# Row picking for the chosen tiles: x split into two float32r parts, float32r one-hot operands, and a new scratch layout over probs_t, work and row_gain

A Trainium2 kernel in raw Bass, reviewed for correctness before it was run.

## The reference

~~~python
import numpy as np
import jax
import jax.numpy as jnp
def _softmax(x, axis=-1):
    return jax.nn.softmax(x, axis=axis)
def _gelu(x):
    return jax.nn.gelu(x, approximate=True)
def _silu(x):
    return jax.nn.silu(x)
def _sigmoid(x):
    return jax.nn.sigmoid(x)
def _layernorm(x, axis=-1, eps=1e-05):
    m = jnp.mean(x, axis=axis, keepdims=True)
    v = jnp.var(x, axis=axis, keepdims=True)
    return (x - m) / jnp.sqrt(v + eps)
def _scatter_add(tgt, idx, src, axis=0):
    return tgt.at[idx].add(src)
def _segment_sum(src, seg, n):
    return jax.ops.segment_sum(src, seg, n)
kernel_name = 'mk_adj_resnorm_d4_adj_r2_6f4469'
def setup_inputs(seed: int=0):
    np.random.seed(seed)
    _w = jnp.asarray
    def _rec_inputs():
        import jax
        import jax.numpy as jnp
        _gk = jax.random.key(seed)
        x = -0.0005146 + 1 * jax.random.normal(jax.random.fold_in(_gk, 1), (8, 1024, 128), jnp.float32)
        _a = jax.random.bernoulli(jax.random.fold_in(_gk, 2), 0.015625, (8, 1024, 1024))
        adj = _a.astype(jnp.int32)
        return (x, adj)
    x, adj = _rec_inputs()
    def _L0_gnn_setup():
        import jax, jax.numpy as jnp
        import numpy as np
        B, N, C, OUT, S = (4, 1024, 128, 128, 25)
        DENSITY = 0.008
        key = jax.random.key(seed)
        kA, kX, kW = jax.random.split(key, 3)
        A = jax.random.bernoulli(kA, DENSITY, (B, N, N)).astype(jnp.int32)
        X = jax.random.normal(kX, (B, N, C), dtype=jnp.float32)
        W = jax.random.normal(kW, (2 * C, OUT), dtype=jnp.float32) * np.float32(1.0 / np.sqrt(2 * C))
        b = jnp.zeros((OUT,), dtype=jnp.float32)
        return {'A': A, 'X': X, 'W': W, 'b': b}
    _L0_gnn_all = _L0_gnn_setup()
    _L0_gnn_in = {k: v for k, v in _L0_gnn_all.items() if k in ('W', 'b')}
    del _L0_gnn_all
    def _L1_gnn_setup():
        import jax, jax.numpy as jnp
        import numpy as np
        ALPHA = 0.2
        SCALE_ATT = 1.0
        NEG_MASK = -9000000000000000.0
        key = jax.random.key(seed)
        k1, k2, k3, k4 = jax.random.split(key, 4)
        B, N, Din, Dout = (32, 512, 128, 128)
        h = jax.random.normal(k1, (B, N, Din), dtype=jnp.float32)
        adj = jax.random.randint(k2, (B, N, N), 0, 2, dtype=jnp.int32)
        W = jax.random.normal(k3, (Dout, Din), dtype=jnp.float32) * (1.0 / np.sqrt(Din))
        b = jnp.zeros((Dout,), dtype=jnp.float32)
        a = jax.random.normal(k4, (2 * Dout,), dtype=jnp.float32) * 0.1
        return {'h': h, 'adj': adj, 'W': W, 'b': b, 'a': a}
    _L1_gnn_all = _L1_gnn_setup()
    _L1_gnn_in = {k: v for k, v in _L1_gnn_all.items() if k in ('W', 'b', 'a')}
    del _L1_gnn_all
    def _L2_gnn_setup():
        import jax, jax.numpy as jnp
        import numpy as np
        ALPHA = 0.2
        NEG_BIG = -9000000000000000.0
        key = jax.random.key(seed)
        k1, k2, k3, k4 = jax.random.split(key, 4)
        B, N, Fin, Fout = (16, 512, 128, 128)
        h = jax.random.normal(k1, (B, N, Fin), dtype=jnp.float32)
        adj = jax.random.randint(k2, (B, N, N), 0, 2, dtype=jnp.int32)
        def xavier(k, shape, gain=1.414):
            fan_in, fan_out = (shape[0], shape[1])
            bound = gain * np.sqrt(6.0 / (fan_in + fan_out))
            return jax.random.uniform(k, shape, jnp.float32, -bound, bound)
        W = xavier(k3, (Fin, Fout))
        a = xavier(k4, (2 * Fout, 1))
        return {'h': h, 'adj': adj, 'W': W, 'a': a}
    _L2_gnn_all = _L2_gnn_setup()
    _L2_gnn_in = {k: v for k, v in _L2_gnn_all.items() if k in ('W', 'a')}
    del _L2_gnn_all
    def _L3_gnn_setup():
        import jax, jax.numpy as jnp
        import numpy as np
        B, N, H = (64, 512, 128)
        NEG = -1000.0
        key = jax.random.key(seed)
        k = jax.random.split(key, 6)
        s = 1.0 / np.sqrt(H).astype(np.float32)
        return {'inputs': jax.random.normal(k[0], (B, N, H), dtype=jnp.float32), 'dep_adjs': jax.random.randint(k[1], (B, N, N), 0, 2, dtype=jnp.int32), 'att_W': jax.random.normal(k[2], (H, H), dtype=jnp.float32) * s, 'W0': jax.random.normal(k[3], (H, H), dtype=jnp.float32) * s, 'b0': jnp.zeros((H,), dtype=jnp.float32), 'W1': jax.random.normal(k[4], (H, H), dtype=jnp.float32) * s, 'b1': jnp.zeros((H,), dtype=jnp.float32)}
    _L3_gnn_all = _L3_gnn_setup()
    _L3_gnn_in = {k: v for k, v in _L3_gnn_all.items() if k in ('att_W', 'W0', 'b0', 'W1', 'b1')}
    del _L3_gnn_all
    return {'x': x, 'adj': adj, 'L0_gnn_W': _L0_gnn_in['W'], 'L0_gnn_b': _L0_gnn_in['b'], 'L1_gnn_W': _L1_gnn_in['W'], 'L1_gnn_b': _L1_gnn_in['b'], 'L1_gnn_a': _L1_gnn_in['a'], 'L2_gnn_W': _L2_gnn_in['W'], 'L2_gnn_a': _L2_gnn_in['a'], 'L3_gnn_att_W': _L3_gnn_in['att_W'], 'L3_gnn_W0': _L3_gnn_in['W0'], 'L3_gnn_b0': _L3_gnn_in['b0'], 'L3_gnn_W1': _L3_gnn_in['W1'], 'L3_gnn_b1': _L3_gnn_in['b1']}
def reference(x, adj, L0_gnn_W, L0_gnn_b, L1_gnn_W, L1_gnn_b, L1_gnn_a, L2_gnn_W, L2_gnn_a, L3_gnn_att_W, L3_gnn_W0, L3_gnn_b0, L3_gnn_W1, L3_gnn_b1):
    import jax
    import jax.numpy as jnp
    def _L0_gnn_ref(A, X, W, b):
        import jax, jax.numpy as jnp
        import numpy as np
        B, N, C, OUT, S = (4, 1024, 128, 128, 25)
        DENSITY = 0.008
        mask = A != 0
        neg_inf = jnp.float32(-jnp.inf)
        pri = -jnp.arange(N, dtype=jnp.float32)
        scores = jnp.where(mask, pri, neg_inf)
        vals, idx = jax.lax.top_k(scores, S)
        valid = vals > neg_inf
        feats = jax.vmap(lambda x, i: x[i])(X, idx)
        feats = jnp.where(valid[..., None], feats, neg_inf)
        agg = feats.max(axis=2)
        degree = mask.sum(axis=-1)
        agg = jnp.where((degree <= S)[..., None], jnp.maximum(agg, 0.0), agg)
        h = jnp.concatenate([X, agg], axis=-1)
        out = jax.nn.relu(jnp.einsum('bnf,fo->bno', h, W) + b)
        return out
    def _L1_gnn_ref(h, adj, W, b, a):
        import jax, jax.numpy as jnp
        import numpy as np
        ALPHA = 0.2
        SCALE_ATT = 1.0
        NEG_MASK = -9000000000000000.0
        z = jnp.einsum('bnd,od->bno', h, W) + b
        Dout = z.shape[-1]
        a1, a2 = (a[:Dout], a[Dout:])
        s1 = jnp.einsum('bnd,d->bn', z, a1)
        s2 = jnp.einsum('bnd,d->bn', z, a2)
        e = jax.nn.leaky_relu(s1[:, :, None] + s2[:, None, :], negative_slope=ALPHA)
        e = jnp.where(adj > 0, e, NEG_MASK) * SCALE_ATT
        attention = jax.nn.softmax(e, axis=-1)
        h_prime = jnp.einsum('bij,bjd->bid', attention, z)
        return jax.nn.elu(h_prime)
    def _L2_gnn_ref(h, adj, W, a):
        import jax, jax.numpy as jnp
        import numpy as np
        ALPHA = 0.2
        NEG_BIG = -9000000000000000.0
        Fout = W.shape[1]
        Wh = jnp.einsum('bnf,fo->bno', h, W)
        a1, a2 = (a[:Fout, 0], a[Fout:, 0])
        f1 = Wh @ a1
        f2 = Wh @ a2
        e = jax.nn.leaky_relu(f1[:, :, None] + f2[:, None, :], negative_slope=ALPHA)
        attention = jnp.where(adj > 0, e, jnp.float32(NEG_BIG))
        attention = jax.nn.softmax(attention, axis=2)
        h_prime = jnp.einsum('bij,bjo->bio', attention, Wh)
        return jax.nn.elu(h_prime)
    def _L3_gnn_ref(inputs, dep_adjs, att_W, W0, b0, W1, b1):
        import jax, jax.numpy as jnp
        import numpy as np
        B, N, H = (64, 512, 128)
        NEG = -1000.0
        mask = jnp.where(dep_adjs == 1, 0.0, NEG).astype(inputs.dtype)
        q = jnp.einsum('bnh,hk->bnk', inputs, att_W)
        score = jnp.einsum('bnk,bmk->bnm', q, inputs) / jnp.sqrt(jnp.asarray(H, inputs.dtype))
        att_adjs = jax.nn.softmax(score + mask, axis=-1)
        x = inputs
        for W, b in ((W0, b0), (W1, b1)):
            xw = jnp.einsum('bnh,hk->bnk', x, W) + b
            x = jnp.tanh(jnp.einsum('bnm,bmk->bnk', att_adjs, xw))
        return x
    x = _layernorm(x + _L0_gnn_ref(adj, x, L0_gnn_W, L0_gnn_b), axis=-1)
    x = _layernorm(x + _L1_gnn_ref(x, adj, L1_gnn_W, L1_gnn_b, L1_gnn_a), axis=-1)
    x = _layernorm(x + _L2_gnn_ref(x, adj, L2_gnn_W, L2_gnn_a), axis=-1)
    x = _layernorm(x + _L3_gnn_ref(x, adj, L3_gnn_att_W, L3_gnn_W0, L3_gnn_b0, L3_gnn_W1, L3_gnn_b1), axis=-1)
    return x
_drawn_inputs = setup_inputs
def setup_inputs(seed=0):
    import zlib
    import numpy as np
    out = dict(_drawn_inputs(seed))
    spreads = {'L0_gnn_b': (0.0, 0.1),
     'L1_gnn_b': (0.0, 0.1),
     'L3_gnn_b0': (0.0, 0.1),
     'L3_gnn_b1': (0.0, 0.1)}
    factors = {}
    for name, (base, spread) in spreads.items():
        noise = np.random.default_rng([zlib.crc32(name.encode()), seed]).standard_normal(out[name].shape)
        drawn = base * np.exp(spread * noise) if base else spread * noise
        out[name] = jnp.asarray(drawn.astype(out[name].dtype))
    for name, factor in factors.items():
        out[name] = (out[name] * factor).astype(out[name].dtype)
    return out
~~~

## The kernel before

This version passed the check below.

Parts that the change does not touch are left out, as marked.

~~~python
import concourse.bass as bass
from concourse import mybir
from contextlib import ExitStack
F32 = mybir.dt.float32
BF16 = mybir.dt.bfloat16
F16 = mybir.dt.float16
I32 = mybir.dt.int32
U32 = mybir.dt.uint32
U8 = mybir.dt.uint8
ALU = mybir.AluOpType
ACT = mybir.ActivationFunctionType
AX = mybir.AxisListType
P = 128
SAMPLES = 25
NEG_SLOPE = 0.2
EPS = 1e-5
GROUP = 4
TOP = 32
PARTS = 3
HALF = 4
RING = 4
LOWEST = -3.0e38
CHOSEN = (2, 3)
PICK = 4
PICKS = -(-SAMPLES // PICK)
RSQRT_GUESS = float(0x5f3759df)
class Signal:
    def __init__(self, ctx, nc, name, per, unit=1, ahead=0):
        self.sem = ctx.enter_context(nc.semaphore(name))
        self.per, self.unit, self.ahead = per, unit, ahead
    def at(self, b, k):
        return b * (self.per * self.unit) + (k + self.ahead) * self.unit
    def raised_by(self, instruction):
        return instruction.then_inc(self.sem, self.unit)
class Steps:
    def __init__(self, eng):
        self.settle = eng.drain
    def done(self, instruction):
        pass
    def link(self, instruction):
        self.settle()
FEED = {0: (1, 2), 1: (1, 3), 2: (2, 0), 3: (2, 1)}
SIDE = {"layer 0": [("keys", 1, 1)],
        "gat 1": [("members", 1, 1)],
        "gat 1 heads": [("keys", 1, 2)],
        "gat 2": [("members", 1, 2)],
        "gat 2 heads": [("keys", 1, 3), ("pool", 1, 0)],
        "attention": [("members", 1, 3), ("pool", 1, 1)],
        "steps": [("pool", 1, 2), ("keys", 2, 0), ("members", 2, 0), ("pool", 1, 3), ("pool", 1, 4),
                  ("pool", 1, 5)],
        "end": [("pool", 1, 6), ("pool", 1, 7)]}
def exists(b, ahead, graphs, in_loop):
    return in_loop or b + ahead < graphs
def build_graph_layers(nc, x, adj, w0, b0, w1, b1, a1, w2, a2, watt, w3a, b3a, w3b, b3b, out):
    B, N, C = x.shape
    T = N // P
    PAIRS = T // 2
    G = N // GROUP
    GP = P // GROUP
    LOOPED = B - 2
    assert C == P and T % RING == 0 and LOOPED % 2 == 0
    x_rows = x.rearrange("b n c -> (b n) c")
    x_tiles = x.rearrange("b (t p) c -> b p t c", p=P)
    out_tiles = out.rearrange("b (t p) c -> b p t c", p=P)
    adj_tiles = adj.rearrange("b (t p) m -> b t p m", p=P)
    with ExitStack() as ctx:
        def sb(name, shape, dt=F32):
            return ctx.enter_context(nc.sbuf_tensor(name, shape, dt))
        def ps(name, shape, dt=F32):
            return ctx.enter_context(nc.psum_tensor(name, shape, dt))
        def signal(name, per, unit=1, ahead=0):
            return Signal(ctx, nc, name, per, unit, ahead)
        ident = sb("ident", [P, P])
        ident_bf = sb("ident_bf", [P, P], BF16)
        ones = sb("ones", [P, P])
        pack_w = sb("pack_w", [P, GP], BF16)
        group_key = sb("group_key", [P, G])
        w0_sb = sb("w0_sb", [P, 2, P])
        bias_in = sb("bias_in", [PARTS, 4, 1, P])
        bias_parts = sb("bias_parts", [PARTS, 4, 1, P], BF16)
        ones_bf = sb("ones_bf", [PARTS, P], BF16)
        gat_w = [sb(f"gat_w{l}", [P, P]) for l in range(2)]
        gat_wt = [sb(f"gat_wt{l}", [P, P]) for l in range(2)]
        gat_a = [sb(f"gat_a{l}", [P, 2]) for l in range(2)]
        gat_srow = [sb(f"gat_srow{l}", [P, 2, P]) for l in range(2)]
        b1_row = sb("b1_row", [1, P])
        b1_col = sb("b1_col", [P, 1])
        score_bias = sb("score_bias", [P, 2])
        neg_score_bias = sb("neg_score_bias", [P, 2])
        watt_sb = sb("watt_sb", [P, P])
        w3_sb = [sb(f"w3_sb{l}", [P, P]) for l in range(2)]
        node_id_i = sb("node_id_i", [P, T], I32)
        node_id = sb("node_id", [P, T])
        ident_h = sb("ident_h", [P, P], F16)
        list_h = sb("list_h", [P, SAMPLES], F16)
        adj_in = sb("adj_in", [P, 2, N], I32)
        adj_bf = sb("adj_bf", [P, 2, N], BF16)
        adj_u8 = [sb(f"adj_u8{i}", [P, T, N], U8) for i in range(2)]
        adj_t = [sb(f"adj_t{i}", [P, T, N], BF16) for i in range(2)]
        degree = [sb(f"degree{i}", [P, T]) for i in range(2)]
        isolated = [sb(f"isolated{i}", [P, T]) for i in range(2)]
        connected = [sb(f"connected{i}", [P, T]) for i in range(2)]
        pool_floor = [sb(f"pool_floor{i}", [P, T]) for i in range(2)]
        keys = sb("keys", [P, 2, G])
        top_keys = sb("top_keys", [P, 2, TOP])
        top_int = sb("top_int", [P, 2, TOP], I32)
        top_base = sb("top_base", [P, 2, TOP], I32)
        top_bit = sb("top_bit", [P, GROUP, 2, TOP], I32)
        members = sb("members", [P, 2, GROUP, TOP])
        top_members = sb("top_members", [P, 2, TOP])
        missing = sb("missing", [P, 2, SAMPLES])
        row_base = sb("row_base", [P, 1])
        row_f = sb("row_f", [P, 2, SAMPLES])
        rows = sb("rows", [P, T, SAMPLES], U32)
        gathered = sb("gathered", [P, RING, SAMPLES * C])
        pooled = sb("pooled", [P, T, C])
        xs = [sb(f"xs{i}", [P, T, C]) for i in range(2)]
        xt = sb("xt", [P, N])
        row_gain = sb("row_gain", [P, N])
        queries = row_gain
        work = sb("work", [P, 3, N])
        relu_part = work[:, 0, :].rearrange("p (t c) -> p t c", t=T)
        exp_part = work[:, 1, :].rearrange("p (t c) -> p t c", t=T)
        probs_t = sb("probs_t", [P, T, N])
        pooled_t = probs_t[:, 0, :]
        x_parts = [probs_t[:, i, 0:N // 2].bitcast(BF16) for i in range(PARTS)]
        x_rest = probs_t[:, 3, :]
        id_row = [probs_t[:, i, N // 2:N // 2 + PICK * P // 2].bitcast(F16) for i in range(2)]
        best_t = probs_t[:, 2, N // 2:N // 2 + P]
        pick_max = probs_t[:, 3, 0:PICKS * P].rearrange("p (g n) -> p g n", g=PICKS)
        one_hot = [[probs_t[:, 4 + 2 * i + j // 4, j % 4 * 256:j % 4 * 256 + 256].bitcast(BF16) for j in range(T)]
                   for i in range(2)]
        bias_rest = work[0:PARTS, 2, 0:4 * P].rearrange("p (b a c) -> p b a c", b=4, a=1)
        bias_part = work[0:PARTS, 2, 4 * P:6 * P].bitcast(BF16).rearrange("p (b a c) -> p b a c", b=4, a=1)
        gat_arep = [work[:, 0, l * 2 * P:(l + 1) * 2 * P].rearrange("p (h c) -> p h c", h=2) for l in range(2)]
        b1_rep = work[:, 1, 0:P]
        group_key_i = row_gain[:, 0:G].bitcast(I32)
        values = sb("values", [P, T, C + 1])
        head = xt[:, :].rearrange("p (t c) -> p t c", t=T)
        iso_row = sb("iso_row", [1, N])
        x_sum = sb("x_sum", [P, 2])
        value_sum = sb("value_sum", [1, C + 1])
        n_nodes = sb("n_nodes", [1, 1])
        top_score = sb("top_score", [P, 2])
        recip_diag = sb("recip_diag", [P, 2, P])
        neg_top = sb("neg_top", [P, 1])
        crest = sb("crest", [P, 1])
        row_shift = sb("row_shift", [P, 1])
        col_shift = sb("col_shift", [P, 1])
        col_gap = sb("col_gap", [P, T])
        col_gain = sb("col_gain", [P, T])
        recip = sb("recip", [P, T])
        neg_max = sb("neg_max", [P, T])
        row_sum = sb("row_sum", [P, T])
        stats = sb("stats", [P, T, 6])
        moments = sb("moments", [P, T, 2])
        rstd = sb("rstd", [P, T])
        spread = sb("spread", [P, T])
        guess = sb("guess", [P, T], I32)
        error = sb("error", [P, T])
        offset = sb("offset", [P, T])
        turn = ps("turn", [P, T, P], BF16)
        packed = ps("packed", [P, 2, G])
        big = ps("big", [P, 4 * 512])
        side = ps("side", [P, N])
        low, high = big[:, 0:N], big[:, N:2 * N]
        low_t = low.rearrange("p (t c) -> p t c", t=T)
        high_t = high.rearrange("p (t c) -> p t c", t=T)
        heads = big[:, :].rearrange("p (t c) -> p t c", t=T)
        side_t = side[:, :].rearrange("p (t c) -> p t c", t=T)
# ... lines 171 to 173 left out
        x_split = ctx.enter_context(nc.semaphore("x_split"))
# ... lines 175 to 182 left out
        weights = ctx.enter_context(nc.semaphore("weights"))
        consts = ctx.enter_context(nc.semaphore("consts"))
        reps_ready = ctx.enter_context(nc.semaphore("reps_ready"))
        setup_psum = ctx.enter_context(nc.semaphore("setup_psum"))
        setup_done = ctx.enter_context(nc.semaphore("setup_done"))
# ... lines 188 to 198 left out
        gathers_begun = ctx.enter_context(nc.semaphore("gathers_begun"))
# ... lines 200 to 239 left out
        N_CONST = 8 + GROUP
        loads = [(w0_sb[:, :, :], w0.rearrange("(h p) o -> p h o", p=P)),
# ... lines 242 to 246 left out
                 (watt_sb[:, :], watt), (w3_sb[0][:, :], w3a), (w3_sb[1][:, :], w3b),
                 ] + [(bias_in[:, i, :, :], bias.rearrange("(a b c) -> a b c", a=1, b=1).to_broadcast([PARTS, 1, P]))
                      for i, bias in enumerate((b0, b1, b3a, b3b))]
        WEIGHTS_IN = 16 * len(loads)
        @block.sync
        def _(sp):
            def load_adj(b, t):
                if not (isinstance(b, int) and b == 0 and t < 2):
                    sp.wait_ge(adj_narrowed.sem, adj_narrowed.at(b, t - 1))
                adj_loaded[t % 2].raised_by(sp.dma_start(adj_in[:, t % 2, :], adj_tiles[b, t]))
# ... lines 257 to 323 left out
        def _(act):
# ... lines 325 to 335 left out
            def take_turned(b, slot, t):
                act.wait_ge(adj_turned.sem, adj_turned.at(b, t + 1))
                adj_t_ready.raised_by(nc.scalar.copy(adj_t[slot][:, :, t * P:(t + 1) * P], turn[:, :, :]))
            def feed(b, slot, layer, part, in_loop):
                ahead, pair = FEED[layer]
                if exists(b, ahead, B, in_loop):
# ... lines 342 to 448 left out
            for pair in range(3):
                first_feed(0, pair)
            act.wait_ge(setup_psum, 1)
            for l in range(2):
                nc.scalar.copy(gat_wt[l][:, :], side[:, l * P:(l + 1) * P])
# ... lines 454 to 456 left out
            nc.scalar.mul(neg_score_bias[:, 1:2], side[:, 256:257], 0.0).then_inc(setup_done, 1)
            act.wait_ge(setup_psum, 2)
            for l in range(2):
                last = nc.scalar.copy(gat_srow[l][:, :, :], high[:, l * 2 * P:(l + 1) * 2 * P].rearrange(
# ... lines 461 to 483 left out
        def _(pe):
# ... lines 485 to 527 left out
            def gat(b, slot, layer, in_loop):
# ... lines 529 to 562 left out
                for j in range(T):
                    pe.wait_ge(gat_probs.sem, gat_probs.at(b, l * T + j + 1))
                    for t in range(T):
                        last = nc.tensor.matmul(heads[:, t, 0:C + 1], probs_t[:, j, t * P:(t + 1) * P],
                                                values[:, j, :], start=False, stop=(j == T - 1),
                                                skip_group_check=True)
                        if j == T - 1 and t % 2 == 1:
                            gat_heads.raised_by(last)
                feed(b, slot, layer, in_loop)
            def graph(b, slot, in_loop):
                pe.wait_ge(x_loaded[slot].sem, x_loaded[slot].at(b, 2 - slot))
                if not (isinstance(b, int) and b == 0):
                    pe.wait_ge(att_tanh.sem, att_tanh.at(b, 0))
                turn_x(b, slot, 0)
# ... lines 577 to 610 left out
                def first_step(h, tiles):
                    for m in tiles:
                        last = nc.tensor.matmul(low[:, halves[h]], values[:, m, 0:C], probs_t[:, m, halves[h]],
                                                start=(m == 0), stop=(m == T - 1))
                    return last
                for t in range(T + 2):
# ... lines 617 to 627 left out
                    if t >= 2:
# ... lines 629 to 631 left out
                        for m in range(T):
                            last = nc.tensor.matmul(side_t[:, m, :], work[:, (t - 2) % 3, m * P:(m + 1) * P],
                                                    recip_diag[:, t % 2, :], start=True, stop=True)
                        att_turned.raised_by(last)
# ... lines 636 to 643 left out
                for t in range(T):
                    for m in range(T):
                        last = nc.tensor.matmul(low_t[:, t, :], probs_t[:, m, t * P:(t + 1) * P], values[:, m, 0:C],
                                                start=(m == 0), stop=(m == T - 1))
                    if t % HALF == HALF - 1:
                        att_heads.raised_by(last)
                feed(b, slot, 3, in_loop)
            pe.wait_ge(consts, N_CONST)
            pe.wait_ge(setup_done, 1)
            for pair in range(3):
                feed_pair(0, 0, pair)
            pe.wait_ge(weights, WEIGHTS_IN)
            pe.wait_ge(reps_ready, 1)
            for l in range(2):
                nc.tensor.transpose(side[:, l * P:(l + 1) * P], gat_w[l][:, :], ident[:, :])
            for h in range(2):
                last = nc.tensor.matmul(side[:, 256:257], b1_rep, gat_a[0][:, h:h + 1],
                                        start=(h == 0), stop=(h == 1))
            last.then_inc(setup_psum, 1)
            pe.wait_ge(setup_done, 2)
            for l in range(2):
                w = gat_w[0] if l == 0 else gat_wt[1]
                for h in range(2):
                    last = nc.tensor.matmul(high[:, (2 * l + h) * P:(2 * l + h + 1) * P], w[:, :],
                                            gat_arep[l][:, h, :], start=True, stop=True)
            last.then_inc(setup_psum, 1)
            pe.wait_ge(setup_done, 3)
            def pick_rows(i):
                def spread_ids(g):
                    if i or g >= 2:
                        pe.wait_ge(ids_ready.sem, ids_ready.at(i, g - 1))
                    for k in range(PICK * g, min(PICK * g + PICK, SAMPLES)):
                        last = nc.tensor.matmul(id_psum[(i + g) % 2][:, k % PICK * P:(k % PICK + 1) * P],
                                                list_h[:, k:k + 1].to_broadcast([P, P]), ident_h[:, :],
                                                start=True, stop=True)
                    ids_spread.raised_by(last)
                pe.wait_ge(list_ready.sem, list_ready.at(i, 1))
                spread_ids(0)
                spread_ids(1)
                for g in range(PICKS):
                    w = min(PICK, SAMPLES - PICK * g) * P
                    pe.wait_ge(one_hot_ready.sem, one_hot_ready.at(i, g + 1))
                    if i or g >= 2:
                        pe.wait_ge(pick_maxed.sem, pick_maxed.at(i, g - 1))
                    for j in range(T):
                        for part in range(PARTS):
                            last = nc.tensor.matmul(picked[(i + g) % 2][:, 0:w], x_parts[part][:, j * P:(j + 1) * P],
                                                    one_hot[(i + g) % 2][j][:, 0:w],
                                                    start=(j == 0 and part == 0),
                                                    stop=(j == T - 1 and part == PARTS - 1))
                    picked_ready.raised_by(last)
                    if g + 2 < PICKS:
                        spread_ids(g + 2)
                pe.wait_ge(best_ready.sem, best_ready.at(i, 1))
                best_turned.raised_by(nc.tensor.transpose(side[:, 0:P], best_t, ident[:, :]))
            feed_pair(0, 0, 3)
            pe.wait_ge(x_split, 1)
            for i in range(len(CHOSEN)):
                pick_rows(i)
                feed_pair(1, 1, i)
            pe.wait_ge(rows_pooled.sem, rows_pooled.at(0, CHOSEN[-1] + 1))
            with pe.Fori(0, LOOPED // 2) as two:
                graph(two * 2, 0, True)
                graph(two * 2 + 1, 1, True)
            for b in range(LOOPED, B):
                graph(b, b % 2, False)
        @block.vector
        def _(dve):
            steps = Steps(dve)
            done, settle, link = steps.done, steps.settle, steps.link
            def bc(ap, shape):
                return ap.to_broadcast(shape)
            def top_32(dst, src):
                for k in range(0, TOP, 8):
                    if k:
                        for i in range(2):
                            done(nc.vector.match_replace(out=src[i], in_to_replace=dst[:, i, k - 8:k],
                                                         in_values=src[i], imm_value=0.0))
                        settle()
                    for i in range(2):
                        done(nc.vector.max(dst[:, i, k:k + 8], src[i]))
                    settle()
            def find_keys(b, slot, pair):
                two = slice(2 * pair, 2 * pair + 2)
                dve.wait_ge(packed_ready.sem, packed_ready.at(b, pair + 1))
                nc.vector.tensor_scalar(isolated[slot][:, two], degree[slot][:, two], 0.0, None, ALU.is_equal)
                nc.vector.tensor_scalar(connected[slot][:, two], degree[slot][:, two], 0.0, None, ALU.is_gt)
                nc.vector.tensor_scalar(pool_floor[slot][:, two], degree[slot][:, two], float(SAMPLES), LOWEST,
                                        ALU.is_gt, ALU.mult)
# ... lines 733 to 739 left out
            def find_members(b, slot, pair):
                two = slice(2 * pair, 2 * pair + 2)
                link(nc.vector.tensor_copy(top_int[:, :, :], top_keys[:, :, :]))
                done(nc.vector.tensor_scalar(top_base[:, :, :], top_int[:, :, :], GROUP, 2,
                                             ALU.logical_shift_right, ALU.logical_shift_left))
# ... lines 745 to 748 left out
                for bit in range(GROUP):
                    done(nc.vector.scalar_tensor_tensor(out=members[:, :, bit, :], in0=top_base[:, :, :],
                                                        scalar=float(bit), in1=top_bit[:, bit, :, :],
                                                        op0=ALU.subtract, op1=ALU.mult))
                settle()
                top_32(top_members, [members[:, i, :, :].rearrange("p g k -> p (g k)") for i in range(2)])
                first = top_members[:, :, 0:SAMPLES]
                link(nc.vector.scalar_tensor_tensor(out=missing[:, :, :], in0=first, scalar=0.0,
                                                    in1=bc(top_members[:, :, 0:1], [P, 2, SAMPLES]),
                                                    op0=ALU.is_equal, op1=ALU.mult))
                link(nc.vector.tensor_tensor(row_f[:, :, :], missing[:, :, :], first, ALU.add))
                link(nc.vector.tensor_scalar(row_f[:, :, :], row_f[:, :, :], -1.0, float(N), ALU.mult, ALU.add))
                rows_ready.raised_by(nc.vector.tensor_scalar(rows[:, two, :], row_f[:, :, :], float(N - 1),
                                                             row_base[:, 0:1], ALU.min, ALU.add))
                if pair == PAIRS - 1:
                    dve.wait_ge(rows_ready.sem, rows_ready.at(b, PAIRS))
                    link(nc.vector.tensor_scalar(row_base[:, :], row_base[:, :], float(N), None, ALU.add))
            def pool_tile(b, slot, t):
                ring = rows_gathered[t % RING]
                skipped = sum(c % RING == t % RING and not (isinstance(b, int) and b == 0 and c > t)
                              for c in CHOSEN)
                dve.wait_ge(ring.sem, ring.at(b, (t // RING + 1 - skipped) * SAMPLES))
                if t == 0 and not (isinstance(b, int) and b == 0):
                    dve.wait_ge(pooled_turned.sem, pooled_turned.at(b, 0))
                link(nc.vector.tensor_reduce(
                    pooled[:, t, :], gathered[:, t % RING, :].rearrange("p (k c) -> p c k", k=SAMPLES), AX.X, ALU.max))
                rows_pooled.raised_by(nc.vector.tensor_scalar(
# ... lines 776 to 785 left out
            def layer_norm(slot):
# ... lines 787 to 789 left out
                settle()
                link(nc.vector.tensor_scalar(spread[:, :], moments[:, :, 1], EPS, None, ALU.add))
                link(nc.vector.tensor_scalar(guess[:, :], spread[:, :].bitcast(I32), 1, None,
                                             ALU.logical_shift_right))
                link(nc.vector.tensor_scalar(rstd[:, :].bitcast(I32), guess[:, :], -1.0, RSQRT_GUESS,
                                             ALU.mult, ALU.add))
                for _ in range(3):
                    link(nc.vector.tensor_tensor(error[:, :], rstd[:, :], rstd[:, :], ALU.mult))
                    link(nc.vector.scalar_tensor_tensor(out=error[:, :], in0=error[:, :], scalar=-0.5,
                                                        in1=spread[:, :], op0=ALU.mult, op1=ALU.mult))
                    link(nc.vector.scalar_tensor_tensor(out=rstd[:, :], in0=error[:, :], scalar=1.5,
                                                        in1=rstd[:, :], op0=ALU.add, op1=ALU.mult))
                norm_scale.raised_by(nc.vector.scalar_tensor_tensor(
                    out=offset[:, :], in0=moments[:, :, 0], scalar=-1.0, in1=rstd[:, :],
                    op0=ALU.mult, op1=ALU.mult))
                for t in range(T // 2):
                    last = nc.vector.tensor_scalar(xs[slot][:, t, :], xs[slot][:, t, :], moments[:, t, 0:1],
                                                   rstd[:, t:t + 1], ALU.subtract, ALU.mult)
                x_normed.raised_by(last)
            def gat(b, slot, layer, in_loop):
                side_work(b, slot, f"gat {layer}", in_loop)
                l = layer - 1
                dve.wait_ge(col_row_psum.sem, col_row_psum.at(b, layer))
                col_row_read.raised_by(nc.vector.tensor_reduce(top_score[:, 1:2], high, AX.X, ALU.max))
                dve.wait_ge(row_psum.sem, row_psum.at(b, layer))
                link(nc.vector.tensor_reduce(top_score[:, 0:1], low, AX.X, ALU.max))
                link(nc.vector.tensor_scalar(neg_top[:, :], top_score[:, 1:2], -1.0, neg_score_bias[:, l:l + 1],
                                             ALU.mult, ALU.add))
                dve.wait_ge(cols_psum.sem, cols_psum.at(b, layer))
                cols = side[:, 0:2 * T].rearrange("p (t h) -> p h t", h=2)
                done(nc.vector.tensor_scalar(col_gap[:, :], cols[:, 1, :], score_bias[:, l:l + 1], neg_top[:, 0:1],
# ... lines 821 to 825 left out
                shifts_ready.raised_by(nc.vector.tensor_scalar(col_shift[:, :], crest[:, :], NEG_SLOPE - 1.0, None,
                                                               ALU.mult))
                dve.wait_ge(row_gain_ready.sem, row_gain_ready.at(b, layer))
                for j in range(T):
                    gat_probs.raised_by(nc.vector.scalar_tensor_tensor(
                        out=probs_t[:, j, :], in0=row_gain[:, :], scalar=col_gain[:, j:j + 1],
                        in1=adj_t[slot][:, j, :], op0=ALU.max, op1=ALU.mult))
                side_work(b, slot, f"gat {layer} heads", in_loop)
                for t in range(0, T, 2):
                    dve.wait_ge(gat_heads.sem, gat_heads.at(b, (l * T + t) // 2 + 1))
                    gat_recip.raised_by(nc.vector.reciprocal(recip[:, t:t + 2], heads[:, t:t + 2, C]))
                for h in range(2):
                    tiles = slice(4 * h, 4 * h + 4)
                    dve.wait_ge(elu_ready.sem, elu_ready.at(b, 2 * l + h + 1))
                    link(nc.vector.scalar_tensor_tensor(out=xs[slot][:, tiles, :], in0=relu_part[:, tiles, :],
                                                        scalar=-1.0, in1=xs[slot][:, tiles, :],
                                                        op0=ALU.add, op1=ALU.add))
                    link(nc.vector.scalar_tensor_tensor(out=xs[slot][:, tiles, :], in0=exp_part[:, tiles, :],
                                                        scalar=1.0, in1=xs[slot][:, tiles, :],
                                                        op0=ALU.min, op1=ALU.add))
                    half_stats(slot, h)
                layer_norm(slot)
            def graph(b, slot, in_loop):
                flat = xs[slot][:, :, :].rearrange("p t c -> p (t c)")
                side_work(b, slot, "layer 0", in_loop)
                for h in range(2):
                    dve.wait_ge(sage_psum.sem, sage_psum.at(b, h + 1))
                    link(nc.vector.scalar_tensor_tensor(out=flat[:, halves[h]], in0=low[:, halves[h]], scalar=0.0,
                                                        in1=flat[:, halves[h]], op0=ALU.max, op1=ALU.add))
                    half_stats(slot, h)
# ... lines 856 to 859 left out
                for t in range(T + 1):
                    if t < T:
                        dve.wait_ge(logits_psum.sem, logits_psum.at(b, t + 1))
                        row_max.raised_by(nc.vector.tensor_reduce(neg_max[:, t:t + 1], (low, high)[t % 2], AX.X,
                                                                  ALU.max, negate=True))
                    if t >= 1:
                        dve.wait_ge(att_exp.sem, att_exp.at(b, t))
                        att_masked.raised_by(nc.vector.scalar_tensor_tensor(
                            out=work[:, (t - 1) % 3, :], in0=adj_u8[slot][:, t - 1, :],
                            scalar=isolated[slot][:, t - 1:t], in1=work[:, (t - 1) % 3, :],
                            op0=ALU.add, op1=ALU.mult, accum_out=row_sum[:, t - 1:t]))
                        settle()
                        link(nc.vector.reciprocal(recip[:, t - 1:t], row_sum[:, t - 1:t]))
                        if t >= 3:
                            dve.wait_ge(att_turned.sem, att_turned.at(b, t - 2))
                        diag_ready.raised_by(nc.vector.tensor_scalar(
                            recip_diag[:, (t + 1) % 2, :], ident[:, :], recip[:, t - 1:t], None, ALU.mult))
                side_work(b, slot, "steps", in_loop)
                for h in range(2):
                    dve.wait_ge(att_tanh.sem, att_tanh.at(b, 2 + h + 1))
                    link(nc.vector.tensor_tensor(
                        flat[:, halves[h]], flat[:, halves[h]],
                        head[:, HALF * h:HALF * h + HALF, :].rearrange("p t c -> p (t c)"), ALU.add))
# ... lines 883 to 885 left out
            x_normed.raised_by(nc.vector.memset(row_base[:, :], 0.0))
            dve.wait_ge(consts, N_CONST)
            settle()
            dve.wait_ge(setup_done, 1)
            for pair in range(2):
                find_keys(0, 0, pair)
                find_members(0, 0, pair)
            dve.wait_ge(weights, WEIGHTS_IN)
            for l in range(2):
                for h in range(2):
                    nc.vector.tensor_copy(gat_arep[l][:, h, :], bc(gat_a[l][:, h:h + 1], [P, P]))
            nc.vector.tensor_copy(b1_rep, bc(b1_col[:, 0:1], [P, P])).then_inc(reps_ready, 1)
            nc.vector.memset(ones_bf[:, :], 1.0)
            for k in range(PARTS):
                link(nc.vector.tensor_copy(bias_part, bias_in[:, :, :, :] if k == 0 else bias_rest))
                link(nc.vector.tensor_tensor(bias_rest, bias_in[:, :, :, :] if k == 0 else bias_rest, bias_part,
                                             ALU.subtract))
                if k == 0:
                    last = nc.vector.tensor_scalar(bias_parts[:, :, :, :], bias_part, ident[0:PARTS, 0:1], None,
                                                   ALU.mult)
                else:
                    last = nc.vector.scalar_tensor_tensor(
                        out=bias_parts[:, :, :, :], in0=bias_part, scalar=ident[0:PARTS, k:k + 1],
                        in1=bias_parts[:, :, :, :], op0=ALU.mult, op1=ALU.add)
                settle()
            def make_one_hot(i, g):
                w = min(PICK, SAMPLES - PICK * g) * P
                dve.wait_ge(ids_ready.sem, ids_ready.at(i, g + 1))
                if i or g >= 2:
                    dve.wait_ge(picked_ready.sem, picked_ready.at(i, g - 1))
                for j in range(T):
                    last = nc.vector.tensor_scalar(one_hot[(i + g) % 2][j][:, 0:w], id_row[(i + g) % 2][:, 0:w],
                                                   node_id[:, j:j + 1], None, ALU.is_equal)
                one_hot_ready.raised_by(last)
            def max_pick(i, g):
                n = min(PICK, SAMPLES - PICK * g)
                dve.wait_ge(picked_ready.sem, picked_ready.at(i, g + 1))
                pick_maxed.raised_by(nc.vector.tensor_reduce(
                    pick_max[:, g, :], picked[(i + g) % 2][:, 0:n * P].rearrange("p (k n) -> p n k", k=n),
                    AX.X, ALU.max))
            def pool_chosen(i, meanwhile):
                t = CHOSEN[i]
                if i:
                    dve.wait_ge(ids_spread.sem, ids_spread.at(i, 0))
                list_ready.raised_by(nc.vector.tensor_copy(list_h[:, :], rows[:, t, :]))
                for g in range(PICKS):
                    make_one_hot(i, g)
                    if g >= 1:
                        max_pick(i, g - 1)
                    for stage, b, k in meanwhile.get(g, []):
                        stage(b, b, k)
                max_pick(i, PICKS - 1)
                settle()
                best_ready.raised_by(nc.vector.tensor_reduce(
                    best_t, pick_max[:, :, :].rearrange("p g n -> p n g"), AX.X, ALU.max))
                dve.wait_ge(best_turned.sem, best_turned.at(i, 1))
                rows_pooled.raised_by(nc.vector.tensor_scalar(
                    pooled[:, t, :], side[:, 0:P], connected[0][:, t:t + 1], pool_floor[0][:, t:t + 1],
                    ALU.mult, ALU.max))
            find_keys(0, 0, 2)
            find_members(0, 0, 2)
            nc.vector.tensor_copy(node_id[:, :], node_id_i[:, :])
            nc.vector.tensor_copy(ident_h[:, :], ident[:, :])
            dve.wait_ge(x_loaded[0].sem, x_loaded[0].at(0, 2))
            x_flat = xs[0][:, :, :].rearrange("p t c -> p (t c)")
            for part in range(PARTS):
                rest = x_rest if part else x_flat
                link(nc.vector.tensor_copy(x_parts[part], rest))
                if part < PARTS - 1:
                    link(nc.vector.tensor_tensor(x_rest, rest, x_parts[part], ALU.subtract))
            dve.sem_inc(x_split, 1)
            pool_tile(0, 0, 0)
            pool_chosen(0, {3: [(pool_tile, 0, 1)], 5: [(find_keys, 0, 3)]})
            pool_chosen(1, {0: [(find_members, 0, 3)], 2: [(find_keys, 1, 0)], 4: [(find_members, 1, 0)]})
            for t in range(4, T):
                pool_tile(0, 0, t)
            dve.wait_ge(setup_done, 3)
            with dve.Fori(0, LOOPED // 2) as two:
                graph(two * 2, 0, True)
                graph(two * 2 + 1, 1, True)
            for b in range(LOOPED, B):
                graph(b, b % 2, False)
_INS = ['x', 'adj', 'L0_gnn_W', 'L0_gnn_b', 'L1_gnn_W', 'L1_gnn_b', 'L1_gnn_a', 'L2_gnn_W', 'L2_gnn_a',
        'L3_gnn_att_W', 'L3_gnn_W0', 'L3_gnn_b0', 'L3_gnn_W1', 'L3_gnn_b1']
def kernel(**inputs):
    import numpy as _np
    import concourse.bacc as _bacc
    from concourse import mybir as _mybir
    from concourse.bass_utils import run_bass_kernel_spmd as _run
    nc = _bacc.Bacc("TRN2", target_bir_lowering=False, num_devices=1)
    arrays, args = {}, []
    for name in _INS:
        a = _np.ascontiguousarray(inputs[name])
        arrays[f"in_{name}_dram"] = a
        args.append(nc.dram_tensor(f"in_{name}_dram", a.shape, _mybir.dt.from_np(a.dtype), kind="ExternalInput").ap())
    out = nc.dram_tensor("out_0_dram", inputs["x"].shape, _mybir.dt.float32, kind="ExternalOutput").ap()
    build_graph_layers(nc, *args, out)
    r = _run(nc, [arrays], core_ids=[0])
    return r.results[0]["out_0_dram"]
~~~

## The change

For the two tiles in CHOSEN, rows of x are picked by one-hot matmuls instead of gathers. The change replaces three bf16 parts of x with two float32r parts, so each group of picks takes 16 matmuls rather than 24 while the parts still add up to nearly full fp32. The float32r operands get tensors of their own dtype, which are placed and released so that probs_t, work and row_gain then take the same bytes. A wait on setup_psum keeps the larger one-hot buffer off the setup operands that live in work.

~~~diff
--- before.py
+++ after.py
@@ -6,8 +6,9 @@
 F16 = mybir.dt.float16
 I32 = mybir.dt.int32
 U32 = mybir.dt.uint32
 U8 = mybir.dt.uint8
+F32R = mybir.dt.float32r
 ALU = mybir.AluOpType
 ACT = mybir.ActivationFunctionType
 AX = mybir.AxisListType
 P = 128
@@ -16,8 +17,9 @@
 EPS = 1e-5
 GROUP = 4
 TOP = 32
 PARTS = 3
+X_PARTS = 2
 HALF = 4
 RING = 4
 LOWEST = -3.0e38
 CHOSEN = (2, 3)
@@ -92,8 +94,15 @@
         node_id_i = sb("node_id_i", [P, T], I32)
         node_id = sb("node_id", [P, T])
         ident_h = sb("ident_h", [P, P], F16)
         list_h = sb("list_h", [P, SAMPLES], F16)
+        with nc.sbuf_tensor("x_parts_r", [P, X_PARTS, N], F32R) as x_parts_r, \
+                nc.sbuf_tensor("pick_pad", [P, 2, N], F32) as _pad, \
+                nc.sbuf_tensor("one_hot_r", [P, T, N], F32R) as one_hot_r:
+            pass
+        probs_t = sb("probs_t", [P, T, N])
+        work = sb("work", [P, 3, N])
+        row_gain = sb("row_gain", [P, N])
         adj_in = sb("adj_in", [P, 2, N], I32)
         adj_bf = sb("adj_bf", [P, 2, N], BF16)
         adj_u8 = [sb(f"adj_u8{i}", [P, T, N], U8) for i in range(2)]
         adj_t = [sb(f"adj_t{i}", [P, T, N], BF16) for i in range(2)]
@@ -115,21 +124,17 @@
         gathered = sb("gathered", [P, RING, SAMPLES * C])
         pooled = sb("pooled", [P, T, C])
         xs = [sb(f"xs{i}", [P, T, C]) for i in range(2)]
         xt = sb("xt", [P, N])
-        row_gain = sb("row_gain", [P, N])
         queries = row_gain
-        work = sb("work", [P, 3, N])
         relu_part = work[:, 0, :].rearrange("p (t c) -> p t c", t=T)
         exp_part = work[:, 1, :].rearrange("p (t c) -> p t c", t=T)
-        probs_t = sb("probs_t", [P, T, N])
         pooled_t = probs_t[:, 0, :]
-        x_parts = [probs_t[:, i, 0:N // 2].bitcast(BF16) for i in range(PARTS)]
-        x_rest = probs_t[:, 3, :]
-        id_row = [probs_t[:, i, N // 2:N // 2 + PICK * P // 2].bitcast(F16) for i in range(2)]
+        x_parts = [x_parts_r[:, i, :] for i in range(X_PARTS)]
+        id_row = [probs_t[:, 2, i * 256:i * 256 + PICK * P // 2].bitcast(F16) for i in range(2)]
         best_t = probs_t[:, 2, N // 2:N // 2 + P]
         pick_max = probs_t[:, 3, 0:PICKS * P].rearrange("p (g n) -> p g n", g=PICKS)
-        one_hot = [[probs_t[:, 4 + 2 * i + j // 4, j % 4 * 256:j % 4 * 256 + 256].bitcast(BF16) for j in range(T)]
+        one_hot = [[one_hot_r[:, 4 * i + j // 2, j % 2 * 512:j % 2 * 512 + 512] for j in range(T)]
                    for i in range(2)]
         bias_rest = work[0:PARTS, 2, 0:4 * P].rearrange("p (b a c) -> p b a c", b=4, a=1)
         bias_part = work[0:PARTS, 2, 4 * P:6 * P].bitcast(BF16).rearrange("p (b a c) -> p b a c", b=4, a=1)
         gat_arep = [work[:, 0, l * 2 * P:(l + 1) * 2 * P].rearrange("p (h c) -> p h c", h=2) for l in range(2)]
@@ -685,13 +690,13 @@
                     pe.wait_ge(one_hot_ready.sem, one_hot_ready.at(i, g + 1))
                     if i or g >= 2:
                         pe.wait_ge(pick_maxed.sem, pick_maxed.at(i, g - 1))
                     for j in range(T):
-                        for part in range(PARTS):
+                        for part in range(X_PARTS):
                             last = nc.tensor.matmul(picked[(i + g) % 2][:, 0:w], x_parts[part][:, j * P:(j + 1) * P],
                                                     one_hot[(i + g) % 2][j][:, 0:w],
                                                     start=(j == 0 and part == 0),
-                                                    stop=(j == T - 1 and part == PARTS - 1))
+                                                    stop=(j == T - 1 and part == X_PARTS - 1))
                     picked_ready.raised_by(last)
                     if g + 2 < PICKS:
                         spread_ids(g + 2)
                 pe.wait_ge(best_ready.sem, best_ready.at(i, 1))
@@ -947,14 +952,12 @@
             nc.vector.tensor_copy(node_id[:, :], node_id_i[:, :])
             nc.vector.tensor_copy(ident_h[:, :], ident[:, :])
             dve.wait_ge(x_loaded[0].sem, x_loaded[0].at(0, 2))
             x_flat = xs[0][:, :, :].rearrange("p t c -> p (t c)")
-            for part in range(PARTS):
-                rest = x_rest if part else x_flat
-                link(nc.vector.tensor_copy(x_parts[part], rest))
-                if part < PARTS - 1:
-                    link(nc.vector.tensor_tensor(x_rest, rest, x_parts[part], ALU.subtract))
+            link(nc.vector.tensor_copy(x_parts[0], x_flat))
+            link(nc.vector.tensor_tensor(x_parts[1], x_flat, probs_t[:, 0, :], ALU.subtract))
             dve.sem_inc(x_split, 1)
+            dve.wait_ge(setup_psum, 2)
             pool_tile(0, 0, 0)
             pool_chosen(0, {3: [(pool_tile, 0, 1)], 5: [(find_keys, 0, 3)]})
             pool_chosen(1, {0: [(find_members, 0, 3)], 2: [(find_keys, 1, 0)], 4: [(find_members, 1, 0)]})
             for t in range(4, T):
~~~

## The check

The check is the build for the chip, then a run in the instruction-level simulator with its race detector on. The run must end, and the outputs must be finite and agree with the reference within bounds. The ways it can end:

A. it passes
B. a data race: two accesses to the same memory (SBUF, PSUM or DRAM) that nothing orders, a PSUM bank conflict among them
C. a semaphore race: a wait that different increments can meet, or an increment or clear that is not ordered with a wait and can change what the wait sees
D. deadlock or hang: instructions wait on each other for ever, whether the build finds the cycle, the simulator stops, or the run times out
E. NaN or inf turns up in an output or on the way
F. wrong values: finite, but they differ from the reference by more than the check allows
G. a read of memory that was never written or still holds another tile's data, or an access out of bounds
H. the build refuses the kernel: no space, an operand or instruction that the hardware rules do not allow, or a check of the builder such as low-precision accumulation
I. the chip stops the program with an error

## The review, before the run

**Address overlay.** The `with` block takes `x_parts_r` (2 rows of 4 KiB per partition), `pick_pad` (2 rows) and `one_hot_r` (8 rows), then releases them in LIFO order. After that come `probs_t` (8), `work` (3) and `row_gain` (1), so both sets span 12 rows from the same base.
- `x_parts_r` lies on probs_t rows 0–1.
- `one_hot_r[0:4]` lies on probs_t rows 4–7.
- `one_hot_r[4:7]` lies on the three work rows, and `one_hot_r[7]` on row_gain.
- Every size is a multiple of 4 KiB, so no padding can shift the two sets apart. Peak SBUF use does not grow.

**Scratch inside probs_t.**
- `id_row` is row 2, columns 0–255 and 256–511; 256 fp32 words give 512 fp16 values, which is `PICK * P`.
- `best_t` is row 2, columns 512–639.
- `pick_max` is row 3, columns 0–895 (7 × 128).
- Nothing overlaps, and the removed `x_rest` frees row 3.

**one_hot[1] against the setup data in work.**
- `gat_arep` and `b1_rep` are read by PE. The first setup group (`b1_rep`) raises setup_psum to 1, and the second (`gat_arep`) raises it to 2.
- DVE now has `dve.wait_ge(setup_psum, 2)` before `pool_chosen`, and the first write of `one_hot[1]` is at i=0, g=1. That closes the hazard.
- `bias_part` and `bias_rest` are touched only by DVE, with drains in between.
- `group_key_i` in row_gain is setup data. DVE waits `setup_done >= 1` long before, which should cover its conversion; the conversion's lines are not shown.

**Deadlock through the new wait.** PE reaches setup_psum 2 after consts, setup_done 1, three `feed_pair` calls, weights, reps_ready and setup_done 2. DVE has already raised reps_ready and run `find_keys` for pairs 0–2. ACT needs only setup_psum 1 to raise setup_done 2. No cycle exists. Both increments come from PE in order and 2 is the final value, so the wait is unambiguous.

**one_hot against PE.** `make_one_hot` still waits `picked_ready.at(i, g - 1)` before reusing a slot. The last read of `one_hot[1]` is i=1, g=6. It precedes `graph` in PE order, and the graph's writers of work and row_gain follow PE results of that graph.

**x_parts.** `link` drains after the copy, so the subtract reads finished data through `probs_t[:, 0, :]`. A second drain precedes `dve.sem_inc(x_split, 1)`, which PE waits for. Those bytes were written, so they are not NaN. The next writer, `pooled_t`, follows PE's graph work as before.

**Loop counts.** Both the loop over parts and `stop` use `X_PARTS`, giving 8 × 2 = 16 matmuls per group. PARTS stays 3 for the biases.

**Dtypes.** Both matmul operands are float32r, and both were written as float32r by DVE, so they are rounded by their producer. Widths are 512 or 128, and one output fits one PSUM bank of 512 fp32. The fp16 ids are below 1024 and so exact.

**Numerics.** The one-hot values are exact. The second part is the rounded residue of the first, so even around 11 kept bits per part leaves an error near 2^-22. If the copy did not round, the residue would be 0 and the result would be no worse than one float32r pass.

**Least trust.** The place is the use of tensors after their release: `x_parts_r` and `one_hot_r` are indexed after their context ends, and part 0 is read back under the name `probs_t`. This is raw static allocation with no Tile ownership, so an address-based simulator should accept it. The other open point is a builder rule on float32r, and the dtype-matched tensors appear made to satisfy it. Hidden ACT or GPSIMD uses of work or row_gain before the graph are a smaller worry.

Chances: A 80%, B 5%, C 1%, D 2%, E 1%, F 2%, G 2%, H 6%, I 1%.

Forecast: A

## The result

The version read memory that it had not written, or went out of bounds.

~~~text
RuntimeError: Attempt to read data for sbuf tensor probs_t (id: 37) accessed memory that's potentially conflicting with
  - x_parts_r (line 98, 
~~~

## The repair

A later version passed the same check. Against the failing version:

~~~diff
--- before.py
+++ after.py
@@ -948,19 +948,19 @@
                     pooled[:, t, :], side[:, 0:P], connected[0][:, t:t + 1], pool_floor[0][:, t:t + 1],
                     ALU.mult, ALU.max))
             find_keys(0, 0, 2)
             find_members(0, 0, 2)
             nc.vector.tensor_copy(node_id[:, :], node_id_i[:, :])
             nc.vector.tensor_copy(ident_h[:, :], ident[:, :])
             dve.wait_ge(x_loaded[0].sem, x_loaded[0].at(0, 2))
             x_flat = xs[0][:, :, :].rearrange("p t c -> p (t c)")
             link(nc.vector.tensor_copy(x_parts[0], x_flat))
-            link(nc.vector.tensor_tensor(x_parts[1], x_flat, probs_t[:, 0, :], ALU.subtract))
+            link(nc.vector.tensor_tensor(x_parts[1], x_flat, x_parts[0].bitcast(F32), ALU.subtract))
             dve.sem_inc(x_split, 1)
             dve.wait_ge(setup_psum, 2)
             pool_tile(0, 0, 0)
             pool_chosen(0, {3: [(pool_tile, 0, 1)], 5: [(find_keys, 0, 3)]})
             pool_chosen(1, {0: [(find_members, 0, 3)], 2: [(find_keys, 1, 0)], 4: [(find_members, 1, 0)]})
             for t in range(4, T):
                 pool_tile(0, 0, t)
             dve.wait_ge(setup_done, 3)
             with dve.Fori(0, LOOPED // 2) as two:
~~~

## Why

The fault is one operand name. DVE writes the first part of x through one tensor and reads it back, one instruction later, through another tensor on the same bytes:

`link(nc.vector.tensor_copy(x_parts[0], x_flat))`
`link(nc.vector.tensor_tensor(x_parts[1], x_flat, probs_t[:, 0, :], ALU.subtract))`

`x_parts[0]` is `x_parts_r[:, 0, :]`. That tensor was allocated in the `with` block at line 98 of the changed file, counted from the hunk header, and line 98 is the line the message gives. The block ends with `pass`, its space is released, and `probs_t = sb("probs_t", [P, T, N])` takes the same start. Row 0 of each tensor is N = 1024 elements of 4 bytes, so `probs_t[:, 0, :]` covers exactly the 4 KiB per partition that the copy filled.

The order of events is then as follows. The copy writes row 0 as `x_parts_r`, `link` drains, and the subtract asks for row 0 as `probs_t`. In the printed setup code nothing has written that row under the name `probs_t`. Those bytes hold data of `x_parts_r`, and the tool refuses: "Attempt to read data for sbuf tensor probs_t (id: 37) accessed memory that's potentially conflicting with", followed by `x_parts_r`. The bytes had been written, but not by the tensor through which they were read.

The version before had no such read. There `x_parts` and `x_rest` were views of `probs_t` itself, made by slicing and `bitcast`, so writer and reader shared one tensor.

No other printed use in the new picking code crosses names. PE reads `x_parts` and `one_hot` through the tensors DVE wrote. `id_row`, `best_t` and `pick_max` are views of `probs_t` rows 2 and 3, which lie over `pick_pad`, and no printed line writes `pick_pad`.

The repair replaces only that operand by `x_parts[0].bitcast(F32)`. It names the same bytes, viewed as fp32 again, through the tensor that wrote them. The check then passes.

Address, engine, order and arithmetic stay the same, so at this layout the repair satisfies the ownership check and changes no value. It does add one real thing: the read no longer depends on `x_parts_r` and `probs_t` starting at the same address.

Nothing else in the change had to be altered. The overlay, without which the two names would not share bytes, `X_PARTS`, the new `id_row` and `one_hot` layouts and `dve.wait_ge(setup_psum, 2)` are all in the passing version unaltered.

Three things are not settled. The message breaks off after the line number and names no instruction, so the repair is what pins the subtract. The tool's exact rule for "potentially conflicting" is not shown. Whether `x_parts[0]` without the `bitcast` would also pass is not run.

## On a chip

The read would probably do no harm on a chip. By the code the two names cover the same bytes, `link` drains between the copy and the subtract, and the Trainium skill's PSUM page says a drain waits until the engine is fully idle. No chip run is shown.

## The review in hindsight

The review found the place and closed it wrongly. It wrote "the subtract reads finished data through `probs_t[:, 0, :]`. … Those bytes were written, so they are not NaN", and later "This is raw static allocation with no Tile ownership, so an address-based simulator should accept it."

The first quotation is true of the bytes. The second was assumed, not checked: that the simulator judges a read by address alone and keeps no record of which tensor owns the bytes. No line of code supports it.

The code did show the mismatch. The tensors come from `nc.sbuf_tensor` under separate names, the first set is released, and `probs_t` is allocated over it. Listing, for each overlaid row, the tensor that last wrote it and the tensor of the next read leaves, in the printed code, one pair that differs: row 0, written as `x_parts_r` and read as `probs_t`. Row 0 has no printed setup write as `probs_t`, so that read had no writer of its own. The old lines also kept both sides inside `probs_t`, and the change dropped that.

The review gave G 2% although its least-trusted place was the failing line. Its address arithmetic and its account of the setup_psum wait agree with the repaired version, which passed with both unchanged.

## What to carry to other kernels

When a change lays one SBUF allocation over another, list for every shared row which tensor last wrote it and through which tensor the next read goes. Equal addresses and a drain between write and read do not satisfy a simulator that tracks bytes per tensor. To read data in another dtype, `bitcast` the tensor that wrote it instead of naming its neighbour on the same bytes.
